# A change to a kernel

A Trainium2 kernel in raw Bass. Each change is traced through the code before it is run; then its result is given, and at the end why.

## The kernel

This version passes the check below.

~~~python
from contextlib import ExitStack
import concourse.bass as bass
from concourse import mybir
P = 128
ALU = mybir.AluOpType
ACT = mybir.ActivationFunctionType
F32 = mybir.dt.float32
I32 = mybir.dt.int32
U32 = mybir.dt.uint32
F32R = mybir.dt.float32r
SPREAD = (5, 6, 9, 24, 26)
def dlrm_tower(nc, dense, ids, tables, w1, b1, w2, b2, w3, out):
    B, D = dense.shape
    F = len(tables)
    N = F + 1
    H1, H2 = w1.shape[1], w2.shape[1]
    M1, M2 = H1 // P, H2 // P
    PAIRS = N * (N - 1) // 2
    R = 2 * P
    ROUNDS = B // R
    assert D == P and B % (2 * R) == 0 and w1.shape[0] == 2 * D + PAIRS
    PASSES = ROUNDS // 2
    Q = 4
    QS = P // Q
    J = N - 1
    JG = -(-J // Q)
    jcount = [min(JG, J - g * JG) for g in range(Q)]
    HALF = QS // 2
    ACT_Q = 3
    rest = [f for f in range(N) if f not in SPREAD]
    groups = []
    for f in rest:
        g = groups[-1] if groups else None
        if g and len(g) < 4 and (len(g) == 1 or f - g[-1] == g[1] - g[0]):
            g.append(f)
        else:
            groups.append([f])
    NG = len(groups)
    X = len(SPREAD)
    V = tables[SPREAD[0] - 1].shape[0]
    KT = 8
    KP = V // KT
    assert V == KP * KT and KP <= P and all(tables[f - 1].shape[0] == V for f in SPREAD)
    KH = KT // 2
    PLACES = 6
    assert X <= PLACES
    at_place = {(place * 1) % PLACES: place for place in range(X)}
    def pair_row(i, j):
        return D + i * N - i * (i + 1) // 2 + (j - i - 1)
    with ExitStack() as ctx:
        def sb(name, shape, dt=F32):
            return ctx.enter_context(nc.sbuf_tensor(name, shape, dt))
        def ps(name, shape):
            return ctx.enter_context(nc.psum_tensor(name, shape, F32))
        def sem(name):
            return ctx.enter_context(nc.semaphore(name))
        ident = sb("ident", [P, P])
        ones = sb("ones", [P, P])
        idx = [sb(f"idx{u}", [P, F], I32) for u in range(2)]
        rows = [sb(f"rows{u}", [P, len(rest), D]) for u in range(2)]
        vecs = [sb(f"vecs{s}", [P, 2, P, N]) for s in range(2)]
        inter = sb("inter", [P, JG, P])
        w_pair = sb("w_pair", [P, JG, H1])
        w_dense = sb("w_dense", [P, H1])
        w_dense2 = sb("w_dense2", [P, H1])
        w2_sb = sb("w2_sb", [P, M1, H2])
        w3_sb = sb("w3_sb", [P, M2])
        b1_sb = sb("b1_sb", [P, M1])
        b2_sb = sb("b2_sb", [P, M2])
        h1_sb = sb("h1_sb", [P, M1, P])
        h2_sb = sb("h2_sb", [P, M2, P])
        y_sb = sb("y_sb", [P, B // P])
        y_rows = sb("y_rows", [B // P, P])
        ids_all = sb("ids_all", [P, B // P, F], I32)
        ids_f = sb("ids_f", [P, B // P, F])
        ids_t = sb("ids_t", [F, B], F32R)
        pick_f = sb("pick_f", [F, X, P])
        pick = sb("pick", [F, X, P], F32R)
        row_of_i = sb("row_of_i", [P, KT], I32)
        row_of = sb("row_of", [P, KT])
        stage = [sb(f"stage{s}", [P, KT, D]) for s in range(2)]
        t_hi = sb("t_hi", [P, X, KT, D], F32R)
        t_lo = sb("t_lo", [P, X, KT, D], F32R)
        onehot = [sb(f"onehot{h}", [P, KH, R], F32R) for h in range(2)]
        vec_ps = [ps(f"vec_ps{k}", [P, 512]) for k in range(2)]
        dots_ps = ps("dots_ps", [P, 2, 512])
        h1_ps = ps("h1_ps", [P, M1, P])
        h2_ps = ps("h2_ps", [P, 512])
        ids_ps = ps("ids_ps", [P, 512])
        fetch_ps = ps("fetch_ps", [P, 512])
        ones_set = sem("ones_set")
        ident_made = sem("ident_made")
        picks_zero = sem("picks_zero")
        picks_made = sem("picks_made")
        picks_cast = sem("picks_cast")
        rows_counted = sem("rows_counted")
        rows_cast = sem("rows_cast")
        ids_in = sem("ids_in")
        ids_cast = sem("ids_cast")
        ids_turned = sem("ids_turned")
        ids_ready = sem("ids_ready")
        staged = [sem(f"staged{s}") for s in range(2)]
        hi_made = sem("hi_made")
        lo_made = sem("lo_made")
        pads_zero = sem("pads_zero")
        pair_w_in = sem("pair_w_in")
        dense_w_in = sem("dense_w_in")
        mlp_w_in = sem("mlp_w_in")
        dense_w_sum = sem("dense_w_sum")
        idx_in = [sem(f"idx_in{u}") for u in range(2)]
        dense_in = [sem(f"dense_in{u}") for u in range(2)]
        gathered = [[sem(f"gathered{u}_{k}") for k in range(NG)] for u in range(2)]
        tiles_begun = sem("tiles_begun")
        transposed = sem("transposed")
        vecs_by_act = sem("vecs_by_act")
        vecs_by_dve = sem("vecs_by_dve")
        ids_spread = sem("ids_spread")
        compared = sem("compared")
        onehot_used = sem("onehot_used")
        fetched = sem("fetched")
        dots_done = sem("dots_done")
        inter_by_act = sem("inter_by_act")
        inter_by_dve = sem("inter_by_dve")
        h1_done = sem("h1_done")
        relu1_done = sem("relu1_done")
        h2_done = sem("h2_done")
        relu2_done = sem("relu2_done")
        y_done = sem("y_done")
        y_kept = sem("y_kept")
        y_turned = sem("y_turned")
        y_ready = sem("y_ready")
        out_written = sem("out_written")
        n_pair_dmas = sum(1 for i in range(N - 1) for g in range(Q)
                          if max(i + 1, g * JG + 1) <= g * JG + jcount[g])
        def items(i, r):
            if isinstance(i, int) and 2 * i + r + 1 == ROUNDS:
                return {}
            last = isinstance(i, int) and 2 * i + r + 2 == ROUNDS
            return {pl: (k, i * (2 * X) + (r + 1) * X + k, not (last and k == X - 1))
                    for pl, k in at_place.items()}
        def passes(eng, step):
            step((0, 0), None)
            with eng.Fori(0, PASSES - 1) as i:
                for v in range(4):
                    step((i, v + 1) if v < 3 else (i + 1, 0), (i, v))
            for v in range(4):
                step((PASSES - 1, v + 1) if v < 3 else None, (PASSES - 1, v))
        block = ctx.enter_context(nc.Block())
        @block.sync
        def _(sp):
            def load_tile(i, v):
                u, t0 = v % 2, i * (4 * P) + v * P
                sp.dma_start(idx[u][:], ids[bass.ds(t0, P), :]).then_inc(idx_in[u], 16)
                sp.dma_start(rows[u][:, 0, :], dense[bass.ds(t0, P), :]).then_inc(dense_in[u], 16)
            load_tile(0, 0)
            sp.dma_start(ids_all[:], ids.rearrange("(t p) f -> p t f", p=P)).then_inc(ids_in, 16)
            load_tile(0, 1)
            for k, f in enumerate(SPREAD):
                if k >= 2:
                    sp.wait_ge(hi_made, k - 1)
                    sp.wait_ge(lo_made, k - 1)
                sp.dma_start(stage[k % 2][0:KP], tables[f - 1].rearrange("(p t) d -> p t d", t=KT)
                             ).then_inc(staged[k % 2], 16)
            with nc.allow_non_contiguous_dma(reason="a few hundred numbers, once"):
                sp.dma_start(b1_sb[:], b1.rearrange("(m p) -> p m", p=P)).then_inc(mlp_w_in, 16)
                sp.dma_start(b2_sb[:], b2.rearrange("(m p) -> p m", p=P)).then_inc(mlp_w_in, 16)
                sp.dma_start(w3_sb[:], w3.rearrange("(m p) o -> p (m o)", p=P)).then_inc(mlp_w_in, 16)
            sp.dma_start(w_dense[:], w1[0:D, :]).then_inc(dense_w_in, 16)
            sp.dma_start(w_dense2[:], w1[D + PAIRS:2 * D + PAIRS, :]).then_inc(dense_w_in, 16)
            sp.dma_start(w2_sb[:], w2.rearrange("(m p) n -> p m n", p=P)).then_inc(mlp_w_in, 16)
            sp.wait_ge(pads_zero, 1)
            for i in range(N - 1):
                for g in range(Q):
                    j0, j1 = max(i + 1, g * JG + 1), g * JG + jcount[g]
                    if j0 <= j1:
                        p, r = g * QS + i, pair_row(i, j0)
                        sp.dma_start(w_pair[p:p + 1, j0 - 1 - g * JG:j1 - g * JG, :],
                                     w1[r:r + j1 - j0 + 1, :].rearrange("(a r) n -> a r n", a=1)
                                     ).then_inc(pair_w_in, 16)
            def refill(i, v):
                sp.wait_ge(transposed, i * (4 * NG) + (v - 1) * NG)
                load_tile(i, v)
            for v in (2, 3):
                refill(0, v)
            with sp.Fori(0, PASSES - 1) as i:
                for v in range(4):
                    sp.wait_ge(transposed, i * (4 * NG) + (v + 3) * NG)
                    load_tile(i + 1, v)
            sp.wait_ge(y_ready, 1)
            sp.dma_start(out.rearrange("(t p) o -> t (p o)", p=P), y_rows[:]).then_inc(out_written, 16)
            sp.wait_ge(out_written, 16)
        @block.gpsimd
        def _(pool):
            def gather_tile(u):
                for k, group in enumerate(groups):
                    for f in group:
                        if f:
                            nc.gpsimd.indirect_dma_start(
                                out=rows[u][:, rest.index(f), :], out_offset=None, in_=tables[f - 1][:, :],
                                in_offset=bass.IndirectOffsetOnAxis(ap=idx[u][:, f - 1:f].bitcast(U32), axis=0),
                            ).then_inc(gathered[u][k], 16)
            pool.iota(row_of_i[:], pattern=[[1, KT]], base=0, channel_multiplier=KT).then_inc(rows_counted, 1)
            pool.memset(ones[:], 1.0).then_inc(ones_set, 1)
            pool.memset(pick_f[:], 0.0).then_inc(picks_zero, 1)
            pool.wait_ge(ones_set, 1)
            pool.affine_select(out=ident[:], in_=ones[:], compare_op=ALU.is_equal, fill=0.0, base=0,
                               pattern=[[-1, P]], channel_multiplier=1).then_inc(ident_made, 1)
            pool.wait_ge(picks_zero, 1)
            for k, f in enumerate(SPREAD):
                pool.affine_select(out=pick_f[:, k, :], in_=pick_f[:, k, :], compare_op=ALU.not_equal, fill=1.0,
                                   base=-(f - 1), pattern=[[0, P]], channel_multiplier=1).then_inc(picks_made, 1)
            with pool.Fori(0, ROUNDS) as i:
                for u in range(2):
                    pool.wait_ge(idx_in[u], i * 16 + 16)
                    pool.sem_inc(tiles_begun, 1)
                    gather_tile(u)
        @block.tensor
        def _(pe):
            def transpose_rows(i, v):
                u = v % 2
                for k, group in enumerate(groups):
                    kk = v * NG + k
                    n_gathers = len([f for f in group if f])
                    pe.wait_ge(gathered[u][k], i * (32 * n_gathers) + (v // 2 + 1) * 16 * n_gathers)
                    if k == 0:
                        pe.wait_ge(dense_in[u], i * 32 + (v // 2 + 1) * 16)
                    freed = vecs_by_dve if kk % 2 else vecs_by_act
                    pe.wait_ge(freed, i * (2 * NG) + kk // 2 + 1)
                    for s, f in enumerate(group):
                        last = pe.transpose(vec_ps[kk % 2][:, s * P:(s + 1) * P], rows[u][:, rest.index(f), :],
                                            ident[:])
                    last.then_inc(transposed, 1)
            def dots(i, v):
                end = (v + 1) * NG
                vs = vecs[v // 2][:, v % 2]
                pe.wait_ge(vecs_by_act, i * (2 * NG) + (end + 1) // 2 + 1)
                pe.wait_ge(vecs_by_dve, i * (2 * NG) + end // 2 + 1)
                if v % 2 == 0:
                    pe.wait_ge(fetched, i * (2 * X) + (v // 2 + 1) * X)
                for b in range(P):
                    q, n = b // QS, b % QS
                    o = (n % HALF) * J
                    last = pe.matmul(dots_ps[q * 32:q * 32 + N, n // HALF, o:o + J], vs[:, b, :],
                                     vs[:, b, 1:N], start=True, stop=True)
                last.then_inc(dots_done, 1)
            def spread_ids(round_, k):
                pe.matmul(ids_ps[:, 0:R], pick[:, k, :], ids_t[:, bass.ds(round_ * R, R)],
                          start=True, stop=True).then_inc(ids_spread, 1)
            def fetch(k, m, more, next_round):
                pe.wait_ge(compared, m * 2 + 2)
                if not (isinstance(m, int) and m == 0):
                    pe.wait_ge(fetched, m)
                for h in range(2):
                    for t in range(KH):
                        for part in (t_hi, t_lo):
                            last = pe.matmul(fetch_ps[:, 0:R], part[0:KP, k, h * KH + t, :], onehot[h][0:KP, t, :],
                                             start=(h == 0 and t == 0 and part is t_hi),
                                             stop=(h == 1 and t == KH - 1 and part is t_lo))
                    last.then_inc(onehot_used, 1)
                    if h == 0 and more:
                        spread_ids(next_round, (k + 1) % X)
            def place(i, v, n):
                work = items(i, v // 2)
                if (v % 2) * 3 + n in work:
                    k, m, more = work[(v % 2) * 3 + n]
                    fetch(k, m, more, i * 2 + v // 2 + 1 + (k == X - 1))
            def layer1(i, v):
                if v == 0:
                    pe.wait_ge(pair_w_in, 16 * n_pair_dmas)
                    pe.wait_ge(dense_w_sum, 1)
                    pe.wait_ge(mlp_w_in, 64)
                pe.wait_ge(inter_by_act, i * (16 * ACT_Q) + (v + 1) * 4 * ACT_Q)
                pe.wait_ge(inter_by_dve, i * (16 * (Q - ACT_Q)) + (v + 1) * 4 * (Q - ACT_Q))
                for m in range(M1):
                    c = slice(m * P, (m + 1) * P)
                    pe.matmul(h1_ps[:, m, :], w_dense[:, c], vecs[v // 2][:, v % 2, :, 0], start=True, stop=False)
                    for jj in range(JG):
                        last = pe.matmul(h1_ps[:, m, :], w_pair[:, jj, c], inter[:, jj, :],
                                         start=False, stop=(jj == JG - 1))
                last.then_inc(h1_done, 1)
            def layer2(i, v):
                pe.wait_ge(relu1_done, i * (4 * M1) + (v + 1) * M1)
                if not (isinstance(i, int) and i == 0 and v == 0):
                    pe.wait_ge(y_kept, i * 4 + v + 1)
                for m in range(M2):
                    for k in range(M1):
                        last = pe.matmul(h2_ps[:, m * P:(m + 1) * P], w2_sb[:, k, m * P:(m + 1) * P],
                                         h1_sb[:, k, :], start=(k == 0), stop=(k == M1 - 1))
                last.then_inc(h2_done, 1)
            def layer3(i, v):
                pe.wait_ge(relu2_done, i * (4 * M2) + (v + 1) * M2)
                for k in range(M2):
                    last = pe.matmul(h2_ps[:, M2 * P:M2 * P + 1], h2_sb[:, k, :], w3_sb[:, k:k + 1],
                                     start=(k == 0), stop=(k == M2 - 1))
                last.then_inc(y_done, 1)
            pe.wait_ge(ident_made, 1)
            pe.wait_ge(ids_cast, 1)
            for n, bank in enumerate((vec_ps[0], vec_ps[1], ids_ps, fetch_ps)):
                for t in range(4):
                    last = pe.transpose(bank[0:F, t * P:(t + 1) * P], ids_f[:, 4 * n + t, :], ident[:])
                last.then_inc(ids_turned, 1)
            pe.wait_ge(ids_ready, 4)
            pe.wait_ge(picks_cast, 1)
            spread_ids(0, 0)
            for k in range(X):
                pe.wait_ge(hi_made, k + 1)
                pe.wait_ge(lo_made, k + 1)
                fetch(k, k, True, 1 if k == X - 1 else 0)
            def step(tile, prev):
                if tile:
                    transpose_rows(*tile)
                    place(*tile, 0)
                if prev:
                    layer1(*prev)
                if tile:
                    dots(*tile)
                    place(*tile, 1)
                if prev:
                    layer2(*prev)
                if tile:
                    place(*tile, 2)
                if prev:
                    layer3(*prev)
            passes(pe, step)
            pe.wait_ge(y_kept, B // P + 1)
            pe.transpose(h1_ps[0:B // P, 0, :], y_sb[:], ident[:]).then_inc(y_turned, 1)
        def copy_vecs(eng, copy, i, v, k, done):
            kk = v * NG + k
            group = groups[k]
            n = len(group)
            step = group[1] - group[0] if n > 1 else 1
            eng.wait_ge(transposed, i * (4 * NG) + kk + 1)
            copy(vecs[v // 2][:, v % 2, :, group[0]:group[-1] + 1:step].rearrange("p b f -> p f b"),
                 vec_ps[kk % 2][:, 0:n * P].rearrange("p (f b) -> p f b", f=n)).then_inc(done, 1)
        def copy_inter(copy, q, g, done):
            n = jcount[g]
            src = dots_ps[q * 32:q * 32 + N, :, 0:HALF * J].rearrange(
                "p h (s j) -> p j h s", j=J)[:, g * JG:g * JG + n]
            dst = inter[g * 32:g * 32 + N, 0:n, q * QS:(q + 1) * QS].rearrange("p j (h s) -> p j h s", h=2)
            copy(dst, src).then_inc(done, 1)
        @block.scalar
        def _(act):
            def copy_fetched(slot, k, m):
                act.wait_ge(onehot_used, m * 2 + 2)
                nc.scalar.copy(vecs[slot][:, :, :, SPREAD[k]],
                               fetch_ps[:, 0:R].rearrange("p (t b) -> p t b", t=2)).then_inc(fetched, 1)
            def place(i, v, n):
                work = items(i, v // 2)
                if (v % 2) * 3 + n in work:
                    k, m, _ = work[(v % 2) * 3 + n]
                    copy_fetched((v // 2 + 1) % 2, k, m)
            act.sem_inc(vecs_by_act, 1)
            for k in range(X):
                act.wait_ge(staged[k % 2], 16 * (k // 2 + 1))
                nc.scalar.copy(t_hi[0:KP, k], stage[k % 2][0:KP]).then_inc(hi_made, 1)
            for k in range(X):
                copy_fetched(0, k, k)
            act.wait_ge(mlp_w_in, 64)
            act.wait_ge(pads_zero, 2)
            def step(tile, prev):
                if tile:
                    i, v = tile
                    for k in range(NG):
                        if (v * NG + k) % 2 == 0:
                            copy_vecs(act, nc.scalar.copy, i, v, k, vecs_by_act)
                    place(i, v, 0)
                if prev:
                    i, v = prev
                    act.wait_ge(h1_done, i * 4 + v + 1)
                    for m in range(M1):
                        nc.scalar.activation(h1_sb[:, m, :], h1_ps[:, m, :], ACT.Relu,
                                             bias=b1_sb[:, m:m + 1]).then_inc(relu1_done, 1)
                if tile:
                    i, v = tile
                    act.wait_ge(dots_done, i * 4 + v + 1)
                    for q in range(ACT_Q):
                        for g in range(Q):
                            copy_inter(nc.scalar.copy, q, g, inter_by_act)
                    place(i, v, 1)
                if prev:
                    i, v = prev
                    act.wait_ge(h2_done, i * 4 + v + 1)
                    for m in range(M2):
                        nc.scalar.activation(h2_sb[:, m, :], h2_ps[:, m * P:(m + 1) * P], ACT.Relu,
                                             bias=b2_sb[:, m:m + 1]).then_inc(relu2_done, 1)
                if tile:
                    place(*tile, 2)
            passes(act, step)
        @block.vector
        def _(dve):
            def compare(k, m):
                dve.wait_ge(ids_spread, m + 1)
                for h in range(2):
                    if not (isinstance(m, int) and m == 0):
                        dve.wait_ge(onehot_used, m * 2 - 1 + h)
                    dve.tensor_tensor(
                        onehot[h][0:KP], ids_ps[0:KP, 0:R].rearrange("p (o r) -> p o r", o=1).to_broadcast([KP, KH, R]),
                        row_of[0:KP, h * KH:(h + 1) * KH].rearrange("p (t o) -> p t o", o=1).to_broadcast([KP, KH, R]),
                        ALU.is_equal).then_inc(compared, 1)
            def place(i, v, n):
                work = items(i, v // 2)
                if (v % 2) * 3 + n in work:
                    k, m, more = work[(v % 2) * 3 + n]
                    if more:
                        compare((k + 1) % X, m + 1)
            dve.sem_inc(vecs_by_dve, 1)
            dve.sem_inc(y_kept, 1)
            dve.wait_ge(ids_in, 16)
            dve.tensor_copy(ids_f[:], ids_all[:]).then_inc(ids_cast, 1)
            dve.wait_ge(rows_counted, 1)
            dve.tensor_copy(row_of[:], row_of_i[:]).then_inc(rows_cast, 1)
            dve.wait_ge(picks_made, X)
            dve.tensor_copy(pick[:], pick_f[:]).then_inc(picks_cast, 1)
            for n, bank in enumerate((vec_ps[0], vec_ps[1], ids_ps, fetch_ps)):
                dve.wait_ge(ids_turned, n + 1)
                dve.tensor_copy(ids_t[:, n * 512:(n + 1) * 512], bank[0:F, :]).then_inc(ids_ready, 1)
            dve.wait_ge(rows_cast, 1)
            dve.memset(w_pair[:], 0.0).then_inc(pads_zero, 1)
            dve.memset(inter[:], 0.0).then_inc(pads_zero, 1)
            for k in range(X):
                dve.wait_ge(hi_made, k + 1)
                dve.tensor_tensor(t_lo[0:KP, k], stage[k % 2][0:KP], t_hi[0:KP, k].bitcast(F32),
                                  ALU.subtract).then_inc(lo_made, 1)
                compare(k, k)
            compare(0, X)
            dve.wait_ge(dense_w_in, 32)
            dve.tensor_tensor(w_dense[:], w_dense[:], w_dense2[:], ALU.add).then_inc(dense_w_sum, 1)
            dve.wait_ge(pads_zero, 2)
            def step(tile, prev):
                if tile:
                    i, v = tile
                    for k in range(NG):
                        if (v * NG + k) % 2 == 1:
                            copy_vecs(dve, dve.tensor_copy, i, v, k, vecs_by_dve)
                    place(i, v, 0)
                    dve.wait_ge(dots_done, i * 4 + v + 1)
                    for q in range(ACT_Q, Q):
                        for g in range(Q):
                            copy_inter(dve.tensor_copy, q, g, inter_by_dve)
                    place(i, v, 1)
                    place(i, v, 2)
                if prev:
                    i, v = prev
                    dve.wait_ge(y_done, i * 4 + v + 1)
                    dve.tensor_copy(y_sb[:, bass.ds(i * 4 + v, 1)], h2_ps[:, M2 * P:M2 * P + 1]).then_inc(y_kept, 1)
            passes(dve, step)
            dve.wait_ge(y_turned, 1)
            dve.tensor_copy(y_rows[:], h1_ps[0:B // P, 0, :]).then_inc(y_ready, 1)
TABLES = [f"tbl_{f}" for f in range(26)]
INPUTS = ["r_dense_features", "ids", *TABLES, "W_top1", "b_top1", "W_top2", "b_top2", "W_top3"]
def kernel(**inputs):
    import numpy as np
    import concourse.bacc as bacc
    from concourse.bass_utils import run_bass_kernel_spmd
    nc = bacc.Bacc("TRN2", target_bir_lowering=False, num_devices=1)
    arrays, aps = {}, {}
    for name in INPUTS:
        a = np.ascontiguousarray(inputs[name])
        arrays[f"in_{name}"] = a
        aps[name] = nc.dram_tensor(f"in_{name}", a.shape, mybir.dt.from_np(a.dtype), kind="ExternalInput").ap()
    batch = aps["r_dense_features"].shape[0]
    out = nc.dram_tensor("out", (batch, 1), F32, kind="ExternalOutput").ap()
    dlrm_tower(nc, aps["r_dense_features"], aps["ids"], [aps[t] for t in TABLES],
               aps["W_top1"], aps["b_top1"], aps["W_top2"], aps["b_top2"], aps["W_top3"], out)
    r = run_bass_kernel_spmd(nc, [arrays], core_ids=[0])
    return r.results[0]["out"]
~~~

## The check

Each version is built for the chip and then run in the instruction-level simulator with its race detector on. The run must end, and the outputs must be finite and agree with the reference within bounds. A version can fail by a data race, a semaphore race, a deadlock, NaN or inf, wrong values, a read of memory that it has not written, or a refusal by the build. The simulator fills memory that was never written with NaN and refuses most reads of bytes that still belong to an earlier tile.

## Change 1, to the kernel above

~~~diff
--- before.py
+++ after.py
@@ -8,8 +8,8 @@
 I32 = mybir.dt.int32
 U32 = mybir.dt.uint32
 F32R = mybir.dt.float32r
-SPREAD = (5, 6, 9, 24, 26)
-def dlrm_tower(nc, dense, ids, tables, w1, b1, w2, b2, w3, out):
+SPREAD = (5, 6, 9, 14, 24, 26)
+def dlrm_tower(nc, dense, ids, tables, w1, w1_laid, b1, w2, b2, w3, out):
     B, D = dense.shape
     F = len(tables)
     N = F + 1
@@ -27,6 +27,7 @@
     jcount = [min(JG, J - g * JG) for g in range(Q)]
     HALF = QS // 2
     ACT_Q = 3
+    NA, ND = ACT_Q * Q + 1, (Q - ACT_Q) * Q
     rest = [f for f in range(N) if f not in SPREAD]
     groups = []
     for f in rest:
@@ -45,8 +46,6 @@
     PLACES = 6
     assert X <= PLACES
     at_place = {(place * 1) % PLACES: place for place in range(X)}
-    def pair_row(i, j):
-        return D + i * N - i * (i + 1) // 2 + (j - i - 1)
     with ExitStack() as ctx:
         def sb(name, shape, dt=F32):
             return ctx.enter_context(nc.sbuf_tensor(name, shape, dt))
@@ -59,10 +58,11 @@
         idx = [sb(f"idx{u}", [P, F], I32) for u in range(2)]
         rows = [sb(f"rows{u}", [P, len(rest), D]) for u in range(2)]
         vecs = [sb(f"vecs{s}", [P, 2, P, N]) for s in range(2)]
-        inter = sb("inter", [P, JG, P])
-        w_pair = sb("w_pair", [P, JG, H1])
-        w_dense = sb("w_dense", [P, H1])
-        w_dense2 = sb("w_dense2", [P, H1])
+        inter = sb("inter", [P, JG + 1, P])
+        x_hi = sb("x_hi", [P, JG + 1, P], F32R)
+        x_lo = sb("x_lo", [P, JG + 1, P], F32R)
+        w_hi = sb("w_hi", [P, JG + 1, H1], F32R)
+        w_lo = sb("w_lo", [P, JG + 1, H1], F32R)
         w2_sb = sb("w2_sb", [P, M1, H2])
         w3_sb = sb("w3_sb", [P, M2])
         b1_sb = sb("b1_sb", [P, M1])
@@ -72,15 +72,26 @@
         y_sb = sb("y_sb", [P, B // P])
         y_rows = sb("y_rows", [B // P, P])
         ids_all = sb("ids_all", [P, B // P, F], I32)
-        ids_f = sb("ids_f", [P, B // P, F])
+        w_dense2 = sb("w_dense2", [P, H1])
+        ids_f = w_dense2[:, 0:B // P * F].rearrange("p (t f) -> p t f", f=F)
         ids_t = sb("ids_t", [F, B], F32R)
-        pick_f = sb("pick_f", [F, X, P])
+        pick_f = inter[0:F, 0:X, :]
         pick = sb("pick", [F, X, P], F32R)
         row_of_i = sb("row_of_i", [P, KT], I32)
         row_of = sb("row_of", [P, KT])
-        stage = [sb(f"stage{s}", [P, KT, D]) for s in range(2)]
+        stage = [sb(f"stage{s}", [P, KT * D]) for s in range(2)]
+        WP = KT * D // H1
+        N_PIECES = X + (JG + 1) // WP
+        assert KT * D % H1 == 0 and (JG + 1) % WP == 0
         t_hi = sb("t_hi", [P, X, KT, D], F32R)
         t_lo = sb("t_lo", [P, X, KT, D], F32R)
+        def piece(n, hi):
+            if n < X:
+                return (t_hi if hi else t_lo)[0:KP, n].rearrange("p t d -> p (t d)")
+            a = (n - X) * WP
+            return (w_hi if hi else w_lo)[:, a:a + WP, :].rearrange("p j n -> p (j n)")
+        def staged_piece(n):
+            return stage[n % 2][0:KP] if n < X else stage[n % 2][:]
         onehot = [sb(f"onehot{h}", [P, KH, R], F32R) for h in range(2)]
         vec_ps = [ps(f"vec_ps{k}", [P, 512]) for k in range(2)]
         dots_ps = ps("dots_ps", [P, 2, 512])
@@ -103,10 +114,11 @@
         hi_made = sem("hi_made")
         lo_made = sem("lo_made")
         pads_zero = sem("pads_zero")
-        pair_w_in = sem("pair_w_in")
         dense_w_in = sem("dense_w_in")
         mlp_w_in = sem("mlp_w_in")
         dense_w_sum = sem("dense_w_sum")
+        x_hi_made = sem("x_hi_made")
+        x_lo_made = sem("x_lo_made")
         idx_in = [sem(f"idx_in{u}") for u in range(2)]
         dense_in = [sem(f"dense_in{u}") for u in range(2)]
         gathered = [[sem(f"gathered{u}_{k}") for k in range(NG)] for u in range(2)]
@@ -130,8 +142,6 @@
         y_turned = sem("y_turned")
         y_ready = sem("y_ready")
         out_written = sem("out_written")
-        n_pair_dmas = sum(1 for i in range(N - 1) for g in range(Q)
-                          if max(i + 1, g * JG + 1) <= g * JG + jcount[g])
         def items(i, r):
             if isinstance(i, int) and 2 * i + r + 1 == ROUNDS:
                 return {}
@@ -155,28 +165,24 @@
             load_tile(0, 0)
             sp.dma_start(ids_all[:], ids.rearrange("(t p) f -> p t f", p=P)).then_inc(ids_in, 16)
             load_tile(0, 1)
-            for k, f in enumerate(SPREAD):
-                if k >= 2:
-                    sp.wait_ge(hi_made, k - 1)
-                    sp.wait_ge(lo_made, k - 1)
-                sp.dma_start(stage[k % 2][0:KP], tables[f - 1].rearrange("(p t) d -> p t d", t=KT)
-                             ).then_inc(staged[k % 2], 16)
-            with nc.allow_non_contiguous_dma(reason="a few hundred numbers, once"):
-                sp.dma_start(b1_sb[:], b1.rearrange("(m p) -> p m", p=P)).then_inc(mlp_w_in, 16)
-                sp.dma_start(b2_sb[:], b2.rearrange("(m p) -> p m", p=P)).then_inc(mlp_w_in, 16)
-                sp.dma_start(w3_sb[:], w3.rearrange("(m p) o -> p (m o)", p=P)).then_inc(mlp_w_in, 16)
-            sp.dma_start(w_dense[:], w1[0:D, :]).then_inc(dense_w_in, 16)
-            sp.dma_start(w_dense2[:], w1[D + PAIRS:2 * D + PAIRS, :]).then_inc(dense_w_in, 16)
-            sp.dma_start(w2_sb[:], w2.rearrange("(m p) n -> p m n", p=P)).then_inc(mlp_w_in, 16)
-            sp.wait_ge(pads_zero, 1)
-            for i in range(N - 1):
-                for g in range(Q):
-                    j0, j1 = max(i + 1, g * JG + 1), g * JG + jcount[g]
-                    if j0 <= j1:
-                        p, r = g * QS + i, pair_row(i, j0)
-                        sp.dma_start(w_pair[p:p + 1, j0 - 1 - g * JG:j1 - g * JG, :],
-                                     w1[r:r + j1 - j0 + 1, :].rearrange("(a r) n -> a r n", a=1)
-                                     ).then_inc(pair_w_in, 16)
+            for n in range(N_PIECES):
+                if n == X:
+                    sp.wait_ge(ids_turned, 4)
+                    sp.dma_start(w_dense2[:], w1[D + PAIRS:2 * D + PAIRS, :]).then_inc(dense_w_in, 16)
+                if n >= 2:
+                    sp.wait_ge(hi_made, n - 1)
+                    sp.wait_ge(lo_made, n - 1)
+                if n < X:
+                    src = tables[SPREAD[n] - 1].rearrange("(p t) d -> p (t d)", t=KT)
+                else:
+                    src = w1_laid[:, (n - X) * WP * H1:(n - X + 1) * WP * H1]
+                sp.dma_start(staged_piece(n), src).then_inc(staged[n % 2], 16)
+                if n == 1:
+                    with nc.allow_non_contiguous_dma(reason="a few hundred numbers, once"):
+                        sp.dma_start(b1_sb[:], b1.rearrange("(m p) -> p m", p=P)).then_inc(mlp_w_in, 16)
+                        sp.dma_start(b2_sb[:], b2.rearrange("(m p) -> p m", p=P)).then_inc(mlp_w_in, 16)
+                        sp.dma_start(w3_sb[:], w3.rearrange("(m p) o -> p (m o)", p=P)).then_inc(mlp_w_in, 16)
+                    sp.dma_start(w2_sb[:], w2.rearrange("(m p) n -> p m n", p=P)).then_inc(mlp_w_in, 16)
             def refill(i, v):
                 sp.wait_ge(transposed, i * (4 * NG) + (v - 1) * NG)
                 load_tile(i, v)
@@ -265,20 +271,19 @@
                     k, m, more = work[(v % 2) * 3 + n]
                     fetch(k, m, more, i * 2 + v // 2 + 1 + (k == X - 1))
             def layer1(i, v):
-                if v == 0:
-                    pe.wait_ge(pair_w_in, 16 * n_pair_dmas)
-                    pe.wait_ge(dense_w_sum, 1)
-                    pe.wait_ge(mlp_w_in, 64)
-                pe.wait_ge(inter_by_act, i * (16 * ACT_Q) + (v + 1) * 4 * ACT_Q)
-                pe.wait_ge(inter_by_dve, i * (16 * (Q - ACT_Q)) + (v + 1) * 4 * (Q - ACT_Q))
+                pe.wait_ge(lo_made, N_PIECES)
+                pe.wait_ge(x_lo_made, i * 4 + v + 1)
                 for m in range(M1):
                     c = slice(m * P, (m + 1) * P)
-                    pe.matmul(h1_ps[:, m, :], w_dense[:, c], vecs[v // 2][:, v % 2, :, 0], start=True, stop=False)
-                    for jj in range(JG):
-                        last = pe.matmul(h1_ps[:, m, :], w_pair[:, jj, c], inter[:, jj, :],
-                                         start=False, stop=(jj == JG - 1))
+                    for jj in range(JG + 1):
+                        pe.matmul(h1_ps[:, m, :], w_hi[:, jj, c], x_hi[:, jj, :], start=(jj == 0), stop=False)
+                        pe.matmul(h1_ps[:, m, :], w_hi[:, jj, c], x_lo[:, jj, :], start=False, stop=False)
+                        last = pe.matmul(h1_ps[:, m, :], w_lo[:, jj, c], x_hi[:, jj, :],
+                                         start=False, stop=(jj == JG))
                 last.then_inc(h1_done, 1)
             def layer2(i, v):
+                if v == 0:
+                    pe.wait_ge(mlp_w_in, 64)
                 pe.wait_ge(relu1_done, i * (4 * M1) + (v + 1) * M1)
                 if not (isinstance(i, int) and i == 0 and v == 0):
                     pe.wait_ge(y_kept, i * 4 + v + 1)
@@ -350,13 +355,20 @@
                     k, m, _ = work[(v % 2) * 3 + n]
                     copy_fetched((v // 2 + 1) % 2, k, m)
             act.sem_inc(vecs_by_act, 1)
-            for k in range(X):
-                act.wait_ge(staged[k % 2], 16 * (k // 2 + 1))
-                nc.scalar.copy(t_hi[0:KP, k], stage[k % 2][0:KP]).then_inc(hi_made, 1)
-            for k in range(X):
-                copy_fetched(0, k, k)
+            def split(n):
+                act.wait_ge(staged[n % 2], 16 * (n // 2 + 1))
+                if n == N_PIECES - 1:
+                    act.wait_ge(dense_w_sum, 1)
+                nc.scalar.copy(piece(n, True), staged_piece(n)).then_inc(hi_made, 1)
+            for n in range(X + 2):
+                if n < X:
+                    split(n)
+                if n >= 2:
+                    copy_fetched(0, n - 2, n - 2)
+            for n in range(X, N_PIECES):
+                split(n)
             act.wait_ge(mlp_w_in, 64)
-            act.wait_ge(pads_zero, 2)
+            act.wait_ge(pads_zero, 1)
             def step(tile, prev):
                 if tile:
                     i, v = tile
@@ -374,9 +386,14 @@
                     i, v = tile
                     act.wait_ge(dots_done, i * 4 + v + 1)
                     for q in range(ACT_Q):
+                        if q == 2:
+                            place(i, v, 1)
                         for g in range(Q):
                             copy_inter(nc.scalar.copy, q, g, inter_by_act)
-                    place(i, v, 1)
+                    nc.scalar.copy(inter[:, JG, :], vecs[v // 2][:, v % 2, :, 0]).then_inc(inter_by_act, 1)
+                    act.wait_ge(inter_by_act, i * (4 * NA) + (v + 1) * NA)
+                    act.wait_ge(inter_by_dve, i * (4 * ND) + (v + 1) * ND)
+                    nc.scalar.copy(x_hi[:], inter[:]).then_inc(x_hi_made, 1)
                 if prev:
                     i, v = prev
                     act.wait_ge(h2_done, i * 4 + v + 1)
@@ -415,17 +432,23 @@
                 dve.wait_ge(ids_turned, n + 1)
                 dve.tensor_copy(ids_t[:, n * 512:(n + 1) * 512], bank[0:F, :]).then_inc(ids_ready, 1)
             dve.wait_ge(rows_cast, 1)
-            dve.memset(w_pair[:], 0.0).then_inc(pads_zero, 1)
+            dve.wait_ge(picks_cast, 1)
             dve.memset(inter[:], 0.0).then_inc(pads_zero, 1)
+            def split(n):
+                dve.wait_ge(hi_made, n + 1)
+                dve.tensor_tensor(piece(n, False), staged_piece(n), piece(n, True).bitcast(F32),
+                                  ALU.subtract).then_inc(lo_made, 1)
             for k in range(X):
-                dve.wait_ge(hi_made, k + 1)
-                dve.tensor_tensor(t_lo[0:KP, k], stage[k % 2][0:KP], t_hi[0:KP, k].bitcast(F32),
-                                  ALU.subtract).then_inc(lo_made, 1)
+                split(k)
                 compare(k, k)
             compare(0, X)
-            dve.wait_ge(dense_w_in, 32)
-            dve.tensor_tensor(w_dense[:], w_dense[:], w_dense2[:], ALU.add).then_inc(dense_w_sum, 1)
-            dve.wait_ge(pads_zero, 2)
+            for n in range(X, N_PIECES):
+                if n == N_PIECES - 1:
+                    dve.wait_ge(dense_w_in, 16)
+                    dve.wait_ge(staged[n % 2], 16 * (n // 2 + 1))
+                    dense_part = stage[n % 2][:, (WP - 1) * H1:WP * H1]
+                    dve.tensor_tensor(dense_part, dense_part, w_dense2[:], ALU.add).then_inc(dense_w_sum, 1)
+                split(n)
             def step(tile, prev):
                 if tile:
                     i, v = tile
@@ -438,6 +461,8 @@
                         for g in range(Q):
                             copy_inter(dve.tensor_copy, q, g, inter_by_dve)
                     place(i, v, 1)
+                    dve.wait_ge(x_hi_made, i * 4 + v + 1)
+                    dve.tensor_tensor(x_lo[:], inter[:], x_hi[:].bitcast(F32), ALU.subtract).then_inc(x_lo_made, 1)
                     place(i, v, 2)
                 if prev:
                     i, v = prev
@@ -448,19 +473,31 @@
             dve.tensor_copy(y_rows[:], h1_ps[0:B // P, 0, :]).then_inc(y_ready, 1)
 TABLES = [f"tbl_{f}" for f in range(26)]
 INPUTS = ["r_dense_features", "ids", *TABLES, "W_top1", "b_top1", "W_top2", "b_top2", "W_top3"]
+def lay_out_w1(w1):
+    import numpy as np
+    n, d, quadrants = 27, 128, 4
+    places = -(-(n - 1) // quadrants)
+    laid = np.zeros((128, places + 1, w1.shape[1]), w1.dtype)
+    for i in range(n - 1):
+        for j in range(i + 1, n):
+            g, jj = divmod(j - 1, places)
+            laid[32 * g + i, jj] = w1[d + i * n - i * (i + 1) // 2 + j - i - 1]
+    laid[:, places] = w1[:d]
+    return laid.reshape(128, -1)
 def kernel(**inputs):
     import numpy as np
     import concourse.bacc as bacc
     from concourse.bass_utils import run_bass_kernel_spmd
     nc = bacc.Bacc("TRN2", target_bir_lowering=False, num_devices=1)
+    given = {name: np.ascontiguousarray(inputs[name]) for name in INPUTS}
+    given["W_top1_laid"] = lay_out_w1(given["W_top1"])
     arrays, aps = {}, {}
-    for name in INPUTS:
-        a = np.ascontiguousarray(inputs[name])
+    for name, a in given.items():
         arrays[f"in_{name}"] = a
         aps[name] = nc.dram_tensor(f"in_{name}", a.shape, mybir.dt.from_np(a.dtype), kind="ExternalInput").ap()
     batch = aps["r_dense_features"].shape[0]
     out = nc.dram_tensor("out", (batch, 1), F32, kind="ExternalOutput").ap()
-    dlrm_tower(nc, aps["r_dense_features"], aps["ids"], [aps[t] for t in TABLES],
-               aps["W_top1"], aps["b_top1"], aps["W_top2"], aps["b_top2"], aps["W_top3"], out)
+    dlrm_tower(nc, aps["r_dense_features"], aps["ids"], [aps[t] for t in TABLES], aps["W_top1"],
+               aps["W_top1_laid"], aps["b_top1"], aps["W_top2"], aps["b_top2"], aps["W_top3"], out)
     r = run_bass_kernel_spmd(nc, [arrays], core_ids=[0])
     return r.results[0]["out"]
~~~

### Trace

1. Hunks in order.
 - `SPREAD` gains 14 (X = 6); `w1_laid` is a new argument; `NA`, `ND` are added; `pair_row` is dropped.
 - `inter` grows to JG+1 slots; `x_hi`, `x_lo`, `w_hi`, `w_lo` (F32R) replace `w_pair` and `w_dense`.
 - `ids_f` becomes a view of `w_dense2`, `pick_f` a view of `inter`; `stage` is flat; `piece` and `staged_piece` are new.
 - Semaphores: `pair_w_in` goes, `x_hi_made` and `x_lo_made` come.
 - SP loads N_PIECES pieces; the 1-row DMAs go.
 - PE `layer1` runs three F32R matmuls per slot; the `mlp_w_in` wait moves to `layer2`.
 - ACT: `split`, interleaved `copy_fetched`, `place(i, v, 1)` moved, dense copy, `x_hi`.
 - DVE: one memset, `split`, dense sum inside a stage piece, `x_lo`.
 - Host: `lay_out_w1`.

2. Shapes. Four 512-column banks fill `ids_t`, so B = 2048 and ROUNDS = 8, PASSES = 4. F = 26, N = 27, JG = 7, `jcount` = 7,7,7,5. The eight PSUM banks bound H1 at 512, and `ids_f` needs 16·26 = 416 columns of `w_dense2`, so H1 = 512, M1 = 4. WP = 1024/512 = 2, 8 % 2 = 0, N_PIECES = 6 + 4 = 10. `rest` has 21 entries in groups [0-3],[4,7],[8,10],[11,12,13],[15-18],[19-22],[23,25]; NG = 7. The table-size assert for field 14 depends on inputs not printed.

3. Does SBUF hold it? H2 is taken as 256. Bytes per partition: ident and ones 1024, idx 208, rows 21504, vecs 55296, inter with x_hi and x_lo 12288, w_hi and w_lo 32768, w2 4096, h1/h2 3072, y 576, ids_all 1664, w_dense2 2048, ids_t 8192, pick 3072, row_of pair 64, stage 8192, t_hi and t_lo 49152, onehot 8192, biases and w3 about 32. The sum is 211440. The Trainium skill gives about 208 KiB usable, leaving about 1,400. Padding of the few small tensors costs tens of bytes. It fits, narrowly, if H2 is 256; H2 = 384 would not fit, and the value is not printed.

4. `pick_f` inside `inter`. Pool memsets and selects rows 0:26, slots 0:6. DVE waits `picks_made` X = 6, copies to `pick`, then `dve.wait_ge(picks_cast, 1)` precedes `dve.memset(inter[:], 0.0)`. The last reader is finished before the memset. ACT waits `pads_zero` 1. DVE's own later `copy_inter` lost its `pads_zero` wait: is memset to copy unordered? The copy waits `dots_done`, which follows PE's wait on `vecs_by_act`, whose step increments follow ACT's `act.wait_ge(pads_zero, 1)`. Closed through that chain.

5. `ids_f` inside `w_dense2`. The DMA over it follows `sp.wait_ge(ids_turned, 4)`, signalled by the last PE transpose of each bank; PE matmuls complete in order by the Trainium skill's TensorE page. No reader remains.

6. Prologue cycle? SP piece n waits `hi_made` and `lo_made` n-1.
 - ACT: split 0, 1, 2, copy_fetched 0, split 3, copy 1, split 4, copy 2, split 5, copies 3, 4, 5, then split 6..9.
 - Split 5 needs piece 5, so `lo_made` 4, DVE split(3), after `compare(2, 2)`, which needs `ids_spread` 3 and `onehot_used` 4: fetch(1), which needs `fetched` 1, made before ACT's split 3. Met.
 - Split 4 needs DVE split(2), after `compare(1, 1)`, from fetch(0). Met.
 - `compare(0, X)` needs spread 7 from fetch(5), which needs `fetched` 5 = copy 4; that comes after split 5 and needs only fetch(4). Met.
 - Piece 9: DVE waits `staged[1]` 80 (pieces 1,3,5,7,9) and `dense_w_in` 16, adds, increments `dense_w_sum`; ACT split(9) waits that; DVE split(9) waits `hi_made` 10. No cycle.
 The add touches slot 7, columns 512:1024 of piece 9 (slots 6, 7), which is JG, where the host puts `w1[:d]`. Its later read by DVE follows `hi_made` 10, which follows `dense_w_sum`. Each staged semaphore has one DMA in flight, since piece n+2 waits for piece n's consumers.

7. Weight layout. Host row `32 * g + i`, slot `jj` from divmod(j-1, 7), source d + i·27 - i(i+1)/2 + j-i-1 equals the removed `pair_row`. `np.zeros` keeps j ≤ i and pad rows zero, and `inter` pads (rows 27..31, slots 5, 6 of g = 3) stay zero from the memset, so no NaN multiplies. `x_hi`, `x_lo`, `w_hi`, `w_lo` are written over all 128 partitions before `layer1` waits `lo_made` 10 and `x_lo_made`.

8. Main-loop counts. ACT adds 12 + 1 = 13 = NA per tile, DVE 4 = ND. Tile 0: ACT waits 13 and 4; tile (1,2): 52+39 = 91 and 16+12 = 28; last (3,3): 208 and 64. `x_hi_made` and `x_lo_made` reach 16. All match.

9. Buffer reuse across tiles T and P = T-1.
 - `inter` by ACT at T against DVE's `x_lo`(P) read: ACT has waited `h1_done`(P), which follows `x_lo_made`(P).
 - `inter` by DVE at T against ACT's `x_hi`(P) read: DVE has waited `x_hi_made`(P).
 - `x_hi` at T against PE's layer1(P): same `h1_done`. `x_lo` at T: `x_hi_made`(T) carries that wait.
 - `dots_ps` at T against copies of P: PE's removed inter waits are replaced by `x_lo_made`(P), after `x_hi_made`(P), after both inter counts.
 - Dense copy from vecs column 0: for odd v DVE wrote it; `dots_done` follows PE's `vecs_by_dve` wait.
 - `h1_ps` rewrite: layer2 of the previous tile waited `relu1_done`.

10. Does the tighter ACT/DVE handshake lock? DVE: inter, place 1, wait `x_hi_made`, `x_lo`, place 2. ACT: q 0, 1, copy of place 1, q 2, dense, `x_hi`. ACT's place 1 needs PE's place 1 fetch, which needs the compare from DVE's place 0, already past. DVE's place 1 compare needs `ids_spread` and `onehot_used` from that same fetch. PE's place 2 needs DVE's place 1 compare and ACT's place 1 copy, both before the handshake. relu2 comes after `x_hi`, and nothing DVE does before `x_hi_made` needs layer3. Closed.

11. X = 6 uses place 5, at n = 2 of odd v. Fetch m = 11 runs in tile (0,1); `dots(0, 2)` waits `fetched` 12 = m 0..11. In the last scheduled fetch `more` is False at k = 5, so no orphan spread. `spread_ids` targets round i·2+v//2+1, plus one at k = 5. Slots written belong to the next round; the older dots on that slot precede the fetch on PE, and ACT waits `onehot_used`. No overlap.

12. Legality and numbers. F32R outputs of ACT and DVE with a `bitcast(F32)` read repeat the t_hi/t_lo form on equally shaped partitions. hi·hi + hi·lo + lo·hi omits only lo·lo. Groups of one bank run one after another, so each m's start clears bits only of completed sums.

13. Weighing. No fault is found in ordering, counts or coverage. The riskiest access is the reuse of `inter`, `x_hi` and `x_lo` across tiles, closed by `act.wait_ge(h1_done, i * 4 + v + 1)` behind `pe.wait_ge(x_lo_made, i * 4 + v + 1)`. Residual risk lies in SBUF space and the unprinted sizes. A pass is forecast.

Verdict before the run: it passes the check (chance of passing: 83 in 100).

### Result

The version passed the check.

## Why change 1 passed

A near version deadlocked:

~~~text
DeadlockException: Deadlock detected!
simulate(): machine quiescent with 49 timeline(s) still parked — deadlock:
  core 0 I-205: parked on SemWait { wait: SyncWait { sync_type: semaphore, id: 121, ant_name: Some("idx_in0"), wait_mode: sem_ge_reg, wait_value: None, wait_reg: Some("Pool_tmp_202") }, receive_overhead_ns: 8 }
  core 0 I-3286: parked on SemWait { wait: SyncWait { sync_type: semaphore, id: 112, ant_name: Some("staged1"), wait_mode: sem_ge_imm, wait_value: Some(48), wait_reg: None }, receive_overhead_ns: 8 }
[cut]
~~~

From that version to this one:

~~~diff
--- before.py
+++ after.py
@@ -361,8 +361,9 @@
                     act.wait_ge(dense_w_sum, 1)
                 nc.scalar.copy(piece(n, True), staged_piece(n)).then_inc(hi_made, 1)
-            for n in range(X):
-                split(n)
-            for k in range(X):
-                copy_fetched(0, k, k)
+            for n in range(X + 2):
+                if n < X:
+                    split(n)
+                if n >= 2:
+                    copy_fetched(0, n - 2, n - 2)
             for n in range(X, N_PIECES):
                 split(n)
~~~

The prologue could most easily have broken, on the ACT queue. `SPREAD` now holds six fields, so piece 5 is a table. SP loads it only after `sp.wait_ge(lo_made, n - 1)`, that is 4. The fourth `lo_made` is DVE's `split(3)`, behind `compare(2, 2)`, which needs `ids_spread` 3 and `onehot_used` 4. Both come from `fetch(1, ...)`, which waits for `fetched` 1, the increment of ACT's first `copy_fetched`.

The near version ran all six splits before any copy. Its message shows a wait for `staged1` at 48, which is `split(5)`'s `16 * (n // 2 + 1)`. The copy that would release it stood behind it on ACT. The parked `idx_in0` wait on Pool is likely a consequence, since SP's refills come after the pieces.

Here `copy_fetched(0, n - 2, n - 2)` under `if n >= 2:` puts copy 0 before split 3, so the cycle is gone. The earlier kernel could split first: with five fields, its last split needed `lo_made` 3, behind `compare(1, 1)`, which needs only fetch 0, and that waits for no copy. The rule, a queue stopped at a wait runs nothing behind it, is shown by the message and the code.

On a chip. No chip run of this version is shown, and a pass in the simulator leaves that open.

The trace in hindsight. The forecast was right. Step 6 decided it: it walked ACT's interleaved order and found `fetched` 1 "made before ACT's split 3", exactly the edge that the near version lacked. Step 13 ranked the reuse of `inter` as riskiest, while the near run shows the prologue order was the tighter place. Step 3 rested on a guessed H2 of 256 and step 2 left the table-size assert for field 14 open; the result settles that the real sizes build and fit, without giving H2.

To carry over. When a prologue double-buffers loads and gains one more piece, follow the last load's wait back through every engine, and check that no increment it needs stands behind the consumer of that load on the same queue.
